# A change to a kernel

A Trainium2 kernel in Tile. Each change is traced through the code before it is run; then its result is given, and at the end why.

## The kernel

This version passes the check below. Parts that the changes do not touch are left out, as marked.

~~~python
from contextlib import ExitStack
import concourse.bass as bass
from concourse import mybir
from concourse.bass import ds
from concourse.masks import make_identity
from concourse._compat import with_exitstack
F32 = mybir.dt.float32
BF16 = mybir.dt.bfloat16
FP8 = mybir.dt.float8e4
I32 = mybir.dt.int32
I8 = mybir.dt.int8
AF = mybir.ActivationFunctionType
OP = mybir.AluOpType
AX = mybir.AxisListType
DVE = mybir.EngineType.DVE
PSUM = bass.MemoryType.PSUM
DRAM = bass.MemoryType.DRAM
L = 128
LE = 125
W = 128
R = 64
EXACT = 0x57 + 0.5
BIG = 1.0e30
LN_EPS = 1e-5
BN_EPS = 1e-5
SLOPE = 0.01
NBC = 8
# ... lines 28 to 31 left out
def tile_gnn_resnorm(ctx: ExitStack, tc, a, out, J):
    nc = tc.nc
    x_in, src, dst, xe_in = a["x"], a["src"], a["dst"], a["edge_attr_64"]
    N, D = x_in.shape
    E = src.shape[0]
    NB = -(-N // L)
    NP = NB * L
    NL = N - (NB - 1) * L
    LJ = LE * J
    S = E // LJ
    LJ2 = L * J
    S2 = -(-E // LJ2)
    LP2 = (E - (S2 - 1) * LJ2) // J
    EP = E // LE
    H = a["L2_gnn_attn_query"].shape[0]
    HD = D // H
    HID = a["L1_gnn_W1"].shape[1]
    CW = D + H
    NC = -(-NB // 2)
    assert E == S * LJ and E == (S2 - 1) * LJ2 + LP2 * J and L <= 2 * LP2
    assert J % 6 == 0 and D == 64 and CW == 68 and S <= 128 and 2 * R == 128 and 3 * HID <= 128 and N % L
    const = ctx.enter_context(tc.tile_pool(name="const", bufs=1))
    keep = ctx.enter_context(tc.tile_pool(name="keep", bufs=1))
    small = ctx.enter_context(tc.tile_pool(name="small", bufs=2))
    dram = ctx.enter_context(tc.tile_pool(name="dram", bufs=1, space=DRAM))
    ps_t = ctx.enter_context(tc.tile_pool(name="ps_t", bufs=2, space=PSUM))
    ps_m = ctx.enter_context(tc.tile_pool(name="ps_m", bufs=2, space=PSUM))
    ps_a = ctx.enter_context(tc.tile_pool(name="ps_a", bufs=2, space=PSUM))
    ps_0 = ExitStack()
    sums_in = [ps_0.enter_context(tc.tile_pool(name="ps_s0", bufs=1, space=PSUM))]
# ... lines 62 to 64 left out
    def chunks(n=NBC):
        return [(b, min(n, NB - b)) for b in range(0, NB, n)]
    x = keep.tile([L, NB, D], F32, name="x")
    nc.vector.memset(x[:, NB - 1, :], 0.0)
    for b0, nb in chunks():
# ... lines 70 to 79 left out
    def weights(name, v, eng=nc.sync):
        k, m = v.shape
        t = const.tile([128, 128 // k, m], F32, name="w_" + name)
        nc.vector.memset(t, 0.0)
        for i in range(128 // k):
            eng.dma_start(t[i * k:(i + 1) * k, i, :], v)
        return t
# ... lines 87 to 92 left out
    ident = const.tile([128, 128], F32, name="ident")
    make_identity(nc, ident)
    tab_d = dram.tile([NP, D], F32, name="tab_d")
    tabg_d = [dram.tile([NP, (HID, HID, D, D)[i]], F32, name=f"tabg_d{i}") for i in range(4)]
    tab2_d = dram.tile([NP, CW], F32, name="tab2_d")
# ... lines 98 to 101 left out
    adj_d = dram.tile([NC, L, NB * 2 * L], FP8, name="adj_d")
    tab = keep.tile([L, NB, CW], F32, name="tab")
    acc = keep.tile([128, NP + W], F32, name="acc")
    dis = keep.tile([L, NB], F32, name="dis")
    deg = keep.tile([L, 2 * NC], F32, name="deg")
    first = keep.tile([L, NB], I32, name="first")
    first2 = keep.tile([L, 2 * NC], I32, name="first2")
    dst_w = keep.tile([LE, S, J], F32, name="dst_w")
    bad4 = keep.tile([L, 4], F32, name="bad4")
    most_a = keep.tile([L, NC * L // QS], F32, name="most_a")
    acc_v = acc[:, 0:NP].rearrange("c (b p) -> c b p", p=L)
    win = keep.tile([1, 2, S], I32, name="win")
    slow = keep.tile([1, 1], I32, name="slow")
    def bc(v, n):
        return v[:L, None, :n].to_broadcast([L, NB, n])
    def per_node(v, n):
        return v[:, :, None].to_broadcast([L, NB, n])
    def features(v, b0, nb):
        c = v.shape[-1]
        g = 128 // c
        pt = ps_t.tile([128, NBC // 2, L], F32, name="pt")
        n = -(-nb // g)
# ... lines 124 to 136 stand in the diff
                             w[0:k * c, 0:k, :].rearrange("q b m -> q (b m)"), start=True, stop=True)
        return pm[:, 0:nb, :]
    def linear(v, w, evict):
        flying = None
        for b0, nb in chunks() + [(NB, 0)]:
            nxt = (features(v, b0, nb), b0, nb) if nb else None
            if flying:
                vT, b1, n = flying
                evict(products(vT, v.shape[-1], w, n), slice(b1, b1 + n))
            flying = nxt
    def from_acc(c, evict):
        for b0, nb in chunks(4):
            pm = ps_m.tile([L, 4, c], F32, name="pm")
            for i in range(nb):
                nc.tensor.matmul(pm[:, i, :], acc_v[0:c, b0 + i, :], ident[0:c, 0:c],
                                 start=True, stop=True)
            evict(pm[:, :nb, :], slice(b0, b0 + nb))
    def rstd(out_, in_, inv_n, eps):
        nc.vector.tensor_scalar(out_, in_, inv_n, eps, op0=OP.mult, op1=OP.add)
        nc.scalar.activation(out_, out_, AF.Sqrt)
# ... lines 157 to 172 stand in the diff
    pk = st0.enter_context(tc.tile_pool(name="pk", bufs=1))
    src_sb = pk.tile([LE, S, J], I32, name="src_sb")
    src_1 = pk.tile([LE, S1, J], I32, name="src_1")
    dst_h = pk.tile([LE, S, J], BF16, name="dst_h")
    dst_l = pk.tile([LE, S, J], BF16, name="dst_l")
    l0 = st0.enter_context(tc.tile_pool(name="l0", bufs=2))
    gp = st0.enter_context(tc.tile_pool(name="gp", bufs=3))
    ohp = st0.enter_context(tc.tile_pool(name="ohp", bufs=2))
    prep = ExitStack()
    pp = prep.enter_context(tc.tile_pool(name="pp", bufs=1))
    src_i = pp.tile([LE, S, J], I32, name="src_i")
    dst_i = pp.tile([LE, S, J], I32, name="dst_i")
    lo_i = pp.tile([LE, S, J], I32, name="lo_i")
    dig = pp.tile([LE, S, J], F32, name="dig")
    by_edge = "(s p j) -> p s j"
    d_f = dst.rearrange("(p i) -> p i", p=LE)
    ef = pp.tile([LE, EP], I32, name="ef")
    en = pp.tile([LE, EP], I32, name="en")
    sf = pp.tile([LE, EP], I32, name="sf")
    nc.scalar.dma_start(src_i[:, 0:S1], src[0:S1 * LJ].rearrange(by_edge, p=LE, j=J))
# ... lines 193 to 195 left out
    for b0, nb in chunks() + [(NB, 0)]:
        if nb:
            flying.append((b0, nb, features(x, b0, nb)))
        if len(flying) > 1 or not nb:
            b1, n, vT = flying.pop(0)
            bs = slice(b1, b1 + n)
# ... lines 202 to 209 left out
    ones = const.tile([128, 128], F32, name="ones")
# ... lines 211 to 214 left out
    iota_p = const.tile([128, 1], F32, name="iota_p")
    nc.gpsimd.iota(iota_p, pattern=[[0, 1]], base=0, channel_multiplier=1,
                   allow_small_or_imprecise_dtypes=True)
# ... lines 218 to 248 left out
    stack2 = const.tile([128, D], F32, name="stack2")
    for i in range(2):
        nc.vector.tensor_copy(stack2[i * D:(i + 1) * D, :], ident[i * D:(i + 1) * D, i * D:(i + 1) * D])
    stack3 = const.tile([3 * HID, HID], F32, name="stack3")
# ... lines 253 to 272 left out
        pe = ps_t.tile([S, LE], F32, name="pt")
# ... lines 274 to 280 left out
    pw = ps_t.tile([1, 2, S], F32, name="pt")
# ... lines 282 to 287 left out
    nc.vector.tensor_scalar(slow, most, 1.0, float(S), op0=OP.min, op1=OP.mult)
    pb = ps_t.tile([LE, S], F32, name="pt")
# ... lines 290 to 300 left out
    def gather(g, c, table, idx):
        n = idx.shape[0]
        for j in range(J):
            nc.gpsimd.indirect_dma_start(
                out=g[0:n, j, 0:c], out_offset=None, in_=table[:, :],
                in_offset=bass.IndirectOffsetOnAxis(ap=idx[:, j:j + 1], axis=0))
# ... lines 307 to 310 left out
    def at(t, s):
# ... lines 312 to 321 left out
    def row_of_edges(pool, v, s):
        n_i = pool.tile([LE, J], I32, name="n_i")
        nc.sync.dma_start(n_i, edges_of(v.rearrange("(e o) -> e o", o=1), s).rearrange("p j o -> p (j o)"))
        lo_i = pool.tile([LE, J], I32, name="lo_i")
        n_f = pool.tile([LE, J], F32, name="n_f")
        row_of(n_i, n_i, lo_i, n_f)
        return n_i
    JH = J // 2
    def one_hot(ohp, rel, j0, places):
        oh = ohp.tile([LE, JH, W], F32, name="oh")
# ... lines 332 to 334 left out
    def add_window(ohp, vals, c, rel, base, places=iota):
        pa = sums_in[-1].tile([c, W], F32, name="pa")
        for j0 in range(0, J, JH):
            oh = one_hot(ohp, rel, j0, places)
            for j in range(JH):
                nc.tensor.matmul(pa, vals[:, j0 + j, 0:c], oh[:, j, :], start=(j0 + j == 0),
                                 stop=(j0 + j == J - 1))
        span = acc[0:c, ds(base, W)]
        nc.vector.tensor_add(span, span, pa)
# ... lines 344 to 348 left out
    def windows(s, v, window, skip):
        rel = small.tile([LE, J], F32, name="rel")
        nc.vector.tensor_copy(rel, at(dst_w, s))
        first_n = first_of(s)
        i = slice(s, s + 1) if isinstance(s, int) else ds(s, 1)
        n_more = nc.values_load(win[0:1, 1, i], min_val=0, max_val=(N - 1) // W,
                                skip_runtime_bounds_check_because="destinations are nodes")
        if not skip:
            window(v, rel, first_n)
        with tc.For_i(0, n_more, 1) as w:
            nc.vector.tensor_scalar_add(rel, rel, -float(W))
            base = nc.s_assert_within(first_n + (w + 1) * W, 0, N - 1,
                                      skip_runtime_bounds_check_because="a window starts at a node")
            window(v, rel, base)
    def degrees(ohd, todo):
        count = ps_a.tile([L, NB], F32, name="pA")
        def products(i, o_h, o_l):
            for j in range(J):
                nc.tensor.matmul(count, o_h[:, j, :], o_l[:, j, :], start=(i + j == 0),
                                 stop=(i == len(todo) - 1 and j == J - 1))
        before = None
# ... lines 370 to 386 left out
        po = ps_t.tile([L, 2, NB], F32, name="pt")
# ... lines 388 to 410 left out
    def adjacency(adp, ohd):
# ... lines 412 to 416 left out
        def turn(c, slots):
            used = adp.tile([L, 2, R], BF16, name="used")
            nc.vector.tensor_tensor(used, deg[:, 2 * c:2 * c + 2, None].to_broadcast([L, 2, R]),
                                    iota_c[:L, None, 0:R].to_broadcast([L, 2, R]), op=OP.is_gt)
            nc.vector.tensor_mul(used, used, slots[:, :, :, 0])
            pt = ps_t.tile([128, 2, 128], BF16, name="pt")
            nc.tensor.transpose(pt[:, 0, 0:L], used.rearrange("p a r -> p (a r)"), ident_h[:L, :L])
            nc.tensor.transpose(pt[:, 1, 0:L], slots[:, :, :, 1].rearrange("p a r -> p (a r)"),
                                ident_h[:L, :L])
            hlT = adp.tile([128, 2, L], BF16, name="hlT")
            nc.vector.tensor_copy(hlT, pt[:, :, 0:L])
            return hlT
# ... lines 429 to 437 left out
        def products(c, q0, adj, o_h, o_l):
            for q1 in range(0, QS, 4):
                pA = ps_a.tile([L, 4, 2, NB], F32, name="pA")
                for q in range(4):
                    nc.tensor.matmul(pA[:, q].rearrange("p a l -> p (a l)"), o_h[:, q1 + q, :],
                                     o_l[:, q1 + q, :], start=True, stop=True)
                nc.scalar.copy(adj[:, :, :, q0 + q1:q0 + q1 + 4], pA.rearrange("p q a l -> p l a q"),
                               saturate=False)
# ... lines 446 to 454 left out
        for c in range(NC):
            adj = adp.tile([L, NB, 2, L], FP8, name="adj")
# ... lines 457 to 473 left out
    with st0:
# ... lines 475 to 484 left out
        def messages(s, xe, g, first_time, fill=lambda: None):
            we = l0.tile([LE, J, H], F32, name="we")
            def turned(k):
                pt = ps_t.tile([128, 3, LE], F32, name="pt")
# ... lines 489 to 496 left out
            for k in range(J // 6):
                if k + 1 < J // 6:
                    xTs.append(turned(k + 1))
                xT = xTs.pop(0)
                pm = ps_m.tile([LE, 3, 2 * CW], F32, name="pm")
                for i in range(3):
                    nc.tensor.matmul(pm[:, i, :], xT[:, i, :], w_bd_f, start=True, stop=True)
                fill()
                pv = pm.rearrange("p i (a c) -> p (i a) c", a=2)
                js = slice(6 * k, 6 * k + 6)
                nc.vector.tensor_add(g[:, js, :], g[:, js, :], pv[:, :, 0:D])
                if first_time:
                    nc.vector.tensor_copy(we[:, js, :], pv[:, :, D:CW])
            nc.scalar.activation(g, g, AF.Relu)
            if first_time:
                nc.sync.dma_start(edges_of(we_d, s), we)
            return g
        xes = [fetch_xe(i) for i in range(2)]
        got = xes[0], fetch_g(0)
        nc.sync.dma_start(src_i[:, S1:S], src[S1 * LJ:E].rearrange(by_edge, p=LE, j=J))
        nc.sync.dma_start(hl_d[0:E, :].rearrange("(p i) k -> p i k", p=LE), hl)
        nc.sync.dma_start(rows_d[E:E + R, :], zero)
        nc.sync.dma_start(hl_d[E:E + R, :], zero_h)
# ... lines 520 to 530 stand in the diff
        for i in range(2):
            nc.vector.tensor_copy(w_bd[i * D:(i + 1) * D, i, D:CW], we4[i * D:(i + 1) * D, :])
        w_bd_f = w_bd.rearrange("p a c -> p (a c)")
        row_of(src_sb, src_i, lo_i, dig)
        prep.close()
        linear(x, u_w1, lambda pm, bs: nc.vector.tensor_add(
            tab[:, bs, 0:D], pm, u_b[:L, None, :].to_broadcast([L, bs.stop - bs.start, D])))
        add0 = lambda v, rel, base: add_window(ohp, v, D, rel, base, iota_c[:, 0:W])
        with ExitStack() as st1:
            adp = st1.enter_context(tc.tile_pool(name="adp", bufs=2))
            ohd = st1.enter_context(tc.tile_pool(name="ohd", bufs=2))
            counting = degrees(ohd, list(range(S)))
            building = adjacency(adp, ohd)
            n_count = S // 5 + 1
            n_build = NC * L // QS + 2
            last, done = None, 0
            for s in range(S + 1):
                nxt = got if s == 0 else (xes[1], fetch_g(1)) if s == 1 else fetch(s) if s < S else None
                if s < n_count:
                    steps = [counting] * 5
                else:
                    upto = -(-n_build * (s - n_count + 1) // (S - n_count))
                    steps, done = [building] * (upto - done), upto
                def fill():
                    if steps:
                        next(steps.pop(), None)
                if last:
                    v = messages(s - 1, *last, True, fill)
                    add0(v, at(dst_w, s - 1), first_of(s - 1))
                while steps:
                    fill()
                last = nxt
            for _ in building:
                pass
            in_order.close()
        n_slow = nc.values_load(slow[0:1, 0:1], min_val=0, max_val=S,
                                skip_runtime_bounds_check_because="it is 0 or that by its making")
        with tc.For_i(0, n_slow, 1) as s:
            windows(s, messages(s, *fetch(s), False), add0, True)
    ps_0.close()
    ps_s = ctx.enter_context(tc.tile_pool(name="ps_s", bufs=2, space=PSUM))
    sums_in.append(ps_s)
# ... lines 573 to 585 stand in the diff
    bad1 = small.tile([L, 1], F32, name="bad1")
    nc.vector.tensor_reduce(bad1, bad4, AX.X, OP.max)
    pbad = ps_t.tile([1, L], F32, name="pt")
    nc.tensor.transpose(pbad, bad1, ident[:L, :L])
    bad_i = keep.tile([1, 1], I32, name="bad_i")
# ... lines 591 to 681 stand in the diff
    nc.vector.tensor_scalar_add(deg_m, deg[:, 0:NB], -0.5)
    with tc.tile_pool(name="gp2", bufs=4) as gp, tc.tile_pool(name="l2", bufs=4) as l2:
        def part_of(v, s):
            n = L if s < S2 - 1 else LP2
            return n, v[s * LJ2:s * LJ2 + n * J].rearrange("(p j) c -> p j c", j=J)
        def fetch2(s):
            we = gp.tile([L, J, H], F32, name="we")
            n, we_s = part_of(we_d, s)
            nc.scalar.dma_start(we[0:n], we_s)
            g = gp.tile([L, J, CW], F32, name="g")
            gather(g, CW, tab2_d, src2[0:n, s, :])
            return we, g
        def put(s, we, g):
            n, rows_s = part_of(rows_d, s)
            nc.vector.tensor_add(g[0:n, :, D:CW], g[0:n, :, D:CW], we[0:n])
            nc.sync.dma_start(rows_s, g[0:n])
        def fetch_runs(b):
            rows = l2.tile([L, R, CW], F32, name="rows")
            s = ends_in(b)
            runs(rows.rearrange("p r c -> p (r c)"), rows_d[0:(s + 1) * LJ2 if s < S2 - 1 else E + R, :],
                 first[:, b:b + 1])
            return rows
        def attention(b, rows):
            cap = l2.tile([L, R], F32, name="cap", bufs=2)
            nc.vector.tensor_scalar(cap, iota[:, 0:R], deg_m[:, b:b + 1], -BIG, op0=OP.subtract, op1=OP.mult)
            pA = ps_a.tile([L, 2, R, H], F32, name="pA")
            lg, ex = pA[:, 0], pA[:, 1]
            nc.vector.tensor_add(lg, rows[:, :, D:CW], q_c[:, b:b + 1, :].to_broadcast([L, R, H]))
            same = l2.tile([L, R, H], F32, name="same", bufs=2)
            nc.scalar.copy(same, lg)
            nc.vector.scalar_tensor_tensor(lg, same, SLOPE, lg, op0=OP.mult, op1=OP.max)
            nc.vector.tensor_tensor(lg, lg, cap[:, :, None].to_broadcast([L, R, H]), op=OP.min)
            mx = l2.tile([L, 1, H], F32, name="mx")
            nc.vector.tensor_reduce(mx[:, 0, :], lg.rearrange("p r h -> p h r"), AX.X, OP.max)
            nc.vector.tensor_scalar_max(mx, mx, -0.1 * BIG)
            nc.vector.tensor_sub(lg, lg, mx.to_broadcast([L, R, H]))
            nc.scalar.activation(ex, lg, AF.Exp)
# ... lines 719 to 725 stand in the diff
                nxt = fetch2(s) if s < S2 else None
                if flying:
                    put(s - 1, *flying)
                flying = nxt
                for d in fetched:
                    attention(*d)
                fetched = []
                while b < NB and ends_in(b) <= s - 1:
                    fetched.append((b, fetch_runs(b)))
                    b += 1
                    if len(fetched) == 2:
                        break
            while b < NB or fetched:
# ... lines 739 to 742 left out
    with tc.For_i(0, n_bad, 1), ExitStack() as st3:
        l2 = st3.enter_context(tc.tile_pool(name="l2s", bufs=1))
        def max_window(t, rel, base):
            lm = l2.tile([LE, H, W], F32, name="lm")
            part = l2.tile([LE, H, W], F32, name="part")
            for j0 in range(0, J, JH):
                oh = one_hot(l2, rel, j0, iota)
# ... lines 750 to 757 left out
            pt = ps_t.tile([W, H, LE], F32, name="pt")
# ... lines 759 to 762 left out
            px = ps_a.tile([H, W], F32, name="pA")
# ... lines 764 to 767 left out
        with tc.For_i(0, S, 1) as s:
# ... lines 769 to 771 left out
            nc.vector.tensor_copy(t, g[:, :, D:CW])
            windows(s, t, max_window, False)
        from_acc(H, lambda pm, bs: nc.vector.tensor_add(qs[:, bs, H:2 * H], pm, qs[:, bs, 0:H]))
        leaky(qs[:, :, H:2 * H], qs[:, :, H:2 * H])
        to_dram(tabq_d, qs, 2 * H)
        nc.vector.memset(acc[0:CW, :], 0.0)
        with tc.For_i(0, S, 1) as s:
            g = l2.tile([LE, J, CW], F32, name="g")
            nc.sync.dma_start(g, edges_of(rows_d, s))
            qd = l2.tile([LE, J, 2 * H], F32, name="qd")
            gather(qd, 2 * H, tabq_d, row_of_edges(l2, dst, s))
            lg = l2.tile([LE, J, H], F32, name="lg")
            nc.vector.tensor_add(lg, g[:, :, D:CW], qd[:, :, 0:H])
            leaky(lg, lg)
            nc.vector.tensor_sub(lg, lg, qd[:, :, H:2 * H])
            nc.scalar.activation(g[:, :, D:CW], lg, AF.Exp)
            hn = g[:, :, 0:D].rearrange("p j (h d) -> p j h d", h=H)
            nc.vector.tensor_mul(hn, hn, g[:, :, D:CW, None].to_broadcast([LE, J, H, HD]))
            windows(s, g, lambda v, rel, base: add_window(l2, v, CW, rel, base), False)
        def sums_of(pm, bs):
# ... lines 792 to 840 stand in the diff
    "L2_gnn_attn_edge", "L2_gnn_bias", "L3_gnn_W1", "L3_gnn_b1", "L3_gnn_gamma1", "L3_gnn_beta1",
    "L3_gnn_W2", "L3_gnn_b2", "L3_gnn_gamma2", "L3_gnn_beta2",
]
_EDGES_A_PARTITION = 30
def kernel(**inputs):
    import numpy as _np
    import concourse.bacc as _bacc
    import concourse.tile as _tile
    from concourse.bass_utils import run_bass_kernel_spmd as _run
    laid = {name: _np.ascontiguousarray(inputs[name]) for name in _INS}
# ... lines 851 to 854 left out
    for name, v in laid.items():
        arrays[f"in_{name}_dram"] = v
        args[name] = nc.dram_tensor(f"in_{name}_dram", v.shape, mybir.dt.from_np(v.dtype), kind="ExternalInput").ap()
    out = nc.dram_tensor("out_0_dram", laid["x"].shape, F32, kind="ExternalOutput").ap()
# ... lines 859 to 862 left out
~~~

## The check

Each version is built for the chip and then run in the instruction-level simulator with its race detector on. The run must end, and the outputs must be finite and agree with the reference within bounds. A version can fail by a data race, a semaphore race, a deadlock, NaN or inf, wrong values, a read of memory that it has not written, or a refusal by the build. The simulator fills memory that was never written with NaN and refuses most reads of bytes that still belong to an earlier tile. Tile gives a tile its slot at its first write; tiles of one tag take their slots in the order in which the code first writes them, while other ready work may be reordered; a deadlock over slots is found when the kernel is built. The race detector takes semaphore waits and drains, with what follows from them, as order. Queue order serves between TensorE's matmuls and transposes, except in the row-tile case below; on another engine it does not order a compute instruction's write after an earlier compute instruction's read, whatever the distance. It also counts as data races, when nothing orders them, two engines on one PSUM bank and 32-partition quadrant, reads included; two matmuls from different row tiles of one tiling mode into one bank and quadrant; and two Pool instructions in which different Q7 cores both read or both write the same 16 partitions, the cores being counted from each operand's start partition. A wait on an engine's compute instruction covers its earlier compute instructions. Most reads of SBUF or PSUM bytes last written under another tensor's name are refused, padding included.

## Change 1, to the kernel above

~~~diff
--- before.py
+++ after.py
@@ -124,13 +124,14 @@
         for i in range(n):
             k = min(g, nb - i * g)
             nc.tensor.transpose(pt[0:k * c, i, :], v[:, b0 + i * g:b0 + i * g + k, :].rearrange("p b c -> p (b c)"), ident)
-        k = min(g, nb) * c
         vT = small.tile([128, NBC // 2, L], F32, name="vT")
-        nc.scalar.copy(vT[0:k, :n, :], pt[0:k, :n, :])
+        for i0, n, k in ((0, nb // g, g * c), (nb // g, 1, nb % g * c)):
+            if n and k:
+                nc.scalar.copy(vT[0:k, i0:i0 + n, :], pt[0:k, i0:i0 + n, :])
         return vT
     def products(vT, c, w, nb):
         g, m = w.shape[1:]
-        pm = ps_m.tile([L, NBC, m], F32, name="pm")
+        pm = ps_m.tile([L, NBC if m <= D else NBC // 2, m], F32, name="pm")
         for i in range(-(-nb // g)):
             k = min(g, nb - i * g)
             nc.tensor.matmul(pm[:, i * g:i * g + k, :].rearrange("p b m -> p (b m)"), vT[0:k * c, i, :],
@@ -157,16 +158,43 @@
         nc.vector.reciprocal(out_, out_)
     def leaky(out_, in_):
         nc.vector.scalar_tensor_tensor(out_, in_, SLOPE, in_, op0=OP.mult, op1=OP.max)
-    def layernorm():
-        st = small.tile([L, NB], F32, name="st")
-        nc.vector.tensor_reduce(st, x, AX.X, OP.add)
+    def norm(v, sq):
+        nb = v.shape[1]
+        st = small.tile([L, NBC], F32, name="st")[:, 0:nb]
+        nc.vector.tensor_reduce(st, v, AX.X, OP.add)
         nc.vector.tensor_scalar_mul(st, st, 1.0 / D)
-        nc.vector.tensor_sub(x, x, per_node(st, D))
-        nc.scalar.activation(hb, x, AF.Square)
-        sv = small.tile([L, NB], F32, name="sv")
-        nc.vector.tensor_reduce(sv, hb, AX.X, OP.add)
-        rstd(sv, sv, 1.0 / D, LN_EPS)
-        nc.vector.tensor_mul(x, x, per_node(sv, D))
+        nc.vector.tensor_sub(v, v, st[:, :, None].to_broadcast([L, nb, D]))
+        nc.scalar.activation(sq, v, AF.Square)
+        yield
+        sv = small.tile([L, NBC], F32, name="sv")[:, 0:nb]
+        nc.vector.tensor_reduce(sv, sq, AX.X, OP.add)
+        nc.vector.tensor_scalar(sv, sv, 1.0 / D, LN_EPS, op0=OP.mult, op1=OP.add)
+        nc.scalar.activation(sv, sv, AF.Sqrt)
+        yield
+        nc.vector.reciprocal(sv, sv)
+        nc.vector.tensor_mul(v, v, sv[:, :, None].to_broadcast([L, nb, D]))
+        yield
+    def split(v, parts, rest):
+        nc.scalar.copy(parts[0], v)
+        yield
+        nc.vector.tensor_sub(rest, v, parts[0])
+        nc.scalar.copy(parts[1], rest)
+        yield
+        nc.vector.tensor_sub(rest, rest, parts[1])
+        nc.scalar.copy(parts[2], rest)
+        yield
+    END = object()
+    def advance(live):
+        for g in live[:]:
+            if next(g, END) is END:
+                live.remove(g)
+    def drive(gens, lag):
+        gens, live, t = list(gens), [], 0
+        while gens or live:
+            if gens and t % lag == 0:
+                live.append(gens.pop(0))
+            advance(live)
+            t += 1
     def to_dram(t_d, v, c):
         nc.sync.dma_start(t_d.rearrange("(p b) c -> p b c", p=L), v[:, :, 0:c])
     st0 = ExitStack()
@@ -520,11 +548,23 @@
         u_w2 = const.tile([D, D], F32, name="u_w2")
         nc.sync.dma_start(u_w2, uwT[D:2 * D, :])
         g1_w1, g1_w2 = weights("g1_w1", a["L1_gnn_W1"]), weights("g1_w2", a["L1_gnn_W2"])
-        g2_wn = weights("g2_wn", a["L2_gnn_W_node"])
+        g2_wn = const.tile([128, 2, CW + H], F32, name="g2_wn")
+        nc.vector.memset(g2_wn, 0.0)
+        wn2 = const.tile([128, D], F32, name="wn2")
+        for i in range(2):
+            nc.sync.dma_start(g2_wn[i * D:(i + 1) * D, i, 0:D], a["L2_gnn_W_node"])
+            nc.sync.dma_start(wn2[i * D:(i + 1) * D, :], a["L2_gnn_W_node"])
         g3_w = [weights("g3_w1", a["L3_gnn_W1"]), weights("g3_w2", a["L3_gnn_W2"])]
         g1_b1, g1_b2 = row("L1_gnn_b1", HID), row("L1_gnn_b2", D)
         a_q, a_k, g2_b = row("L2_gnn_attn_query", D), row("L2_gnn_attn_key", D), row("L2_gnn_bias", D)
         bn_p = [[row(f"L3_gnn_{n}{i}", D) for n in ("b", "gamma", "beta")] for i in (1, 2)]
+        wa2 = const.tile([128, D], F32, name="wa2")
+        wa4 = const.tile([128, H], F32, name="wa4")
+        for v, at_c in ((a_k, D), (a_q, CW)):
+            nc.vector.tensor_mul(wa2, wn2, v)
+            nc.vector.tensor_reduce(wa4, wa2.rearrange("p (h d) -> p h d", h=H), AX.X, OP.add)
+            for i in range(2):
+                nc.vector.tensor_copy(g2_wn[i * D:(i + 1) * D, i, at_c:at_c + H], wa4[i * D:(i + 1) * D, :])
         nc.vector.tensor_mul(we2, we2, a_e)
         we4 = const.tile([128, H], F32, name="we4")
         nc.vector.tensor_reduce(we4, we2.rearrange("p (h d) -> p h d", h=H), AX.X, OP.add)
@@ -573,13 +613,10 @@
     late = ctx.enter_context(tc.tile_pool(name="late", bufs=1))
     hb = late.tile([L, NB, D], F32, name="hb")
     den = late.tile([L, NB, H], F32, name="den")
-    for b0, nb in chunks():
-        pm = ps_m.tile([L, NBC, D], F32, name="pm")
-        for i in range(nb):
-            nc.tensor.matmul(pm[:, i, :], acc_v[0:D, b0 + i, :], u_w2, start=True, stop=True)
-        nc.vector.tensor_add(hb[:, b0:b0 + nb, :], pm[:, :nb, :], tab[:, b0:b0 + nb, 0:D])
-    nc.vector.scalar_tensor_tensor(x, hb, 0.0, x, op0=OP.max, op1=OP.add)
-    layernorm()
+    qs = late.tile([L, NB, 2 * H], F32, name="qs")
+    src2 = late.tile([L, S2, J], I32, name="src2")
+    ones_l = small.tile([L, L], F32, name="ones_l", bufs=1)
+    nc.vector.tensor_scalar(ones_l, iota_p[:, 0:1].to_broadcast([L, L]), float(NL), None, op0=OP.is_lt)
     nc.vector.tensor_reduce(bad4[:, 2:3], most_a, AX.X, OP.max)
     for i, most_ok in enumerate((0.5, R + 0.5, EXACT, 0.5)):
         nc.vector.tensor_scalar(bad4[:, i:i + 1], bad4[:, i:i + 1], most_ok, None, op0=OP.is_gt)
@@ -591,91 +628,170 @@
     nc.vector.tensor_reduce(bad_i, pbad, AX.X, OP.max)
     n_bad = nc.values_load(bad_i[0:1, 0:1], min_val=0, max_val=1,
                            skip_runtime_bounds_check_because="it is 0 or 1 by its making")
-    def scaled(pm, bs):
-        m = pm.shape[-1]
-        nc.vector.tensor_mul(tab[:, bs, 0:m], pm,
-                             dis[:, bs, None].to_broadcast([L, bs.stop - bs.start, m]))
-    def hb_of(c):
-        return hb.rearrange("p b c -> p (b c)")[:, 0:NB * c].rearrange("p (b c) -> p b c", c=c)
-    def split(c, parts):
-        rest = hb_of(c)
-        v = tab[:, :, 0:c]
-        for i, part in enumerate(parts):
-            nc.vector.tensor_copy(part, v)
-            if i < 2:
-                nc.vector.tensor_sub(rest, v, part)
-                v = rest
-    def aggregate(c, t_d):
-        o = hb_of(c)
-        with tc.tile_pool(name="ag", bufs=2) as ag:
-            if 3 * c <= 128:
-                three = ag.tile([L, NB, 3 * c], BF16, name="three", bufs=1)
-                split(c, [three[:, :, i * c:(i + 1) * c] for i in range(3)])
-                part, one, stack = three, None, stack3
-            else:
-                part = ag.tile([L, NB, 2 * c], BF16, name="three", bufs=1)
-                one, stack = ag.tile([L, NB, c], BF16, name="one", bufs=1), stack2
-                split(c, [part[:, :, 0:c], part[:, :, c:2 * c], one])
-            m = part.shape[-1]
-            for k in range(0, NC, 2):
-                nk = min(2, NC - k)
-                nb = min(2 * nk, NB - 2 * k)
-                w = nb * L // nk
-                adj = ag.tile([L, 2, NB, 2 * L], FP8, name="adj", bufs=3)
-                for i in range(nk):
-                    nc.sync.dma_start(adj[:, i].rearrange("p l q -> p (l q)").bitcast(I8), adj_d[k + i].bitcast(I8))
-                pa = ps_a.tile([m, 2, 2 * L], F32, name="pA")
-                def add(b, ps, v):
-                    nc.tensor.matmul(pa[ps, 0:nk, 0:w], v[:, b, :], adj[:, 0:nk, b, 0:w], start=(b == 0 and v is part),
-                                     stop=(b == NB - 1 and v is part))
-                for b in range(NB - 1):
-                    add(b, slice(0, m), part)
-                for b in range(NB if one is not None else 0):
-                    add(b, slice(b % 2 * c, b % 2 * c + c), one)
-                add(NB - 1, slice(0, m), part)
-                sa = ag.tile([m, 2, 2 * L], F32, name="sa")
-                nc.scalar.copy(sa[:, 0:nk, 0:w], pa[:, 0:nk, 0:w])
-                pm = ps_m.tile([L, 4, c], F32, name="pm")
-                for r in range(nb):
-                    nc.tensor.matmul(pm[:, r, :], sa[:, r // 2, r % 2 * L:(r % 2 + 1) * L], stack[0:m, 0:c],
-                                     start=True, stop=True)
-                bs = slice(2 * k, 2 * k + nb)
-                nc.vector.tensor_add(o[:, bs, :], pm[:, 0:nb, :], tab[:, bs, 0:c])
-        with tc.For_i(0, n_bad, 1), tc.tile_pool(name="ags", bufs=1) as ags:
-            to_dram(t_d, tab, c)
-            nc.vector.memset(acc[0:c, :], 0.0)
-            with tc.For_i(0, S, 1) as s:
-                g = ags.tile([LE, J, c], F32, name="g")
-                gather(g, c, t_d, row_of_edges(ags, src, s))
-                windows(s, g, lambda v, rel, base: add_window(ags, v, c, rel, base), False)
-            from_acc(c, lambda pm, bs: nc.vector.tensor_add(o[:, bs, :], pm, tab[:, bs, 0:c]))
-        nc.vector.tensor_mul(o, o, per_node(dis, c))
-        return o
-    src2 = late.tile([L, S2, J], I32, name="src2")
-    with tc.tile_pool(name="p2", bufs=1) as p2:
-        n2 = p2.tile([L, S2, J], I32, name="n2")
-        lo2 = p2.tile([L, S2, J], I32, name="lo2")
-        f2 = p2.tile([L, S2, J], F32, name="f2")
-        nc.scalar.dma_start(n2[:, 0:S2 - 1, :], src[0:(S2 - 1) * LJ2].rearrange("(s p j) -> p s j", p=L, j=J))
-        nc.scalar.dma_start(n2[0:LP2, S2 - 1, :], src[(S2 - 1) * LJ2:E].rearrange("(p j) -> p j", j=J))
-        nc.scalar.dma_start(n2[LP2:L, S2 - 1, :], src[E - (L - LP2) * J:E].rearrange("(p j) -> p j", j=J))
+    acc_x = acc[:, 0:NB * D].rearrange("p (b c) -> p b c", c=D)
+    hb_f = hb.rearrange("p b c -> p (b c)")
+    h_1, h_2 = (hb_f[:, i * NB * HID:(i + 1) * NB * HID].rearrange("p (b c) -> p b c", c=HID) for i in range(2))
+    def by_node(v, bs, n):
+        return v[:, bs, None].to_broadcast([L, bs.stop - bs.start, n])
+    def by_column(v, bs):
+        return v[:L, None, :].to_broadcast([L, bs.stop - bs.start, v.shape[-1]])
+    def scaled_parts(v, c, w, bs, turn, parts):
+        nb = bs.stop - bs.start
+        vT = turn(v, bs.start, nb)
+        yield
+        pm = products(vT, v.shape[-1], w, nb)
+        yield
+        nc.vector.tensor_mul(tab[:, bs, 0:c], pm, by_node(dis, bs, c))
+        yield from split(tab[:, bs, 0:c], [p[:, bs, :] for p in parts], hb_f[:, bs.start * c:bs.stop * c].rearrange(
+            "p (b c) -> p b c", c=c))
+    def three_parts(ag, c, name):
+        if 3 * c <= 128:
+            t = ag.tile([L, NB, 3 * c], BF16, name=name, bufs=1)
+            return t, None, [t[:, :, i * c:(i + 1) * c] for i in range(3)], stack3
+        t = ag.tile([L, NB, 2 * c], BF16, name=name, bufs=1)
+        one = ag.tile([L, NB, c], BF16, name="one", bufs=1)
+        return t, one, [t[:, :, 0:c], t[:, :, c:2 * c], one], stack2
+    def aggregate(ag, three, v, c, post, aside=lambda k: None):
+        part, one, _, stack = three
+        m = part.shape[-1]
+        live = []
+        def sums(pa, bs):
+            nb = bs.stop - bs.start
+            sa = ag.tile([m, 4 * L], F32, name="sa")
+            nc.scalar.copy(sa[:, 0:nb * L], pa.rearrange("m a q -> m (a q)")[:, 0:nb * L])
+            yield
+            pm = ps_m.tile([L, 4, c], F32, name="pm")
+            nc.tensor.matmul(pm[:, 0:nb, :], ident, v[:, bs, :], start=True, stop=False)
+            for r in range(nb):
+                nc.tensor.matmul(pm[:, r, :], sa[:, r * L:(r + 1) * L], stack[0:m, 0:c], start=False, stop=(r == nb - 1))
+            yield
+            yield from post(pm[:, 0:nb, :], bs)
+        for k in range(0, NC, 2):
+            nk = min(2, NC - k)
+            nb = min(2 * nk, NB - 2 * k)
+            w = nb * L // nk
+            adj = ag.tile([L, 2, NB, 2 * L], FP8, name="adj", bufs=3)
+            for i in range(nk):
+                nc.sync.dma_start(adj[:, i].rearrange("p l q -> p (l q)").bitcast(I8), adj_d[k + i].bitcast(I8))
+            pa = ps_a.tile([m, 2, 2 * L], F32, name="pA")
+            steps = 0
+            def add(b, ps, t):
+                nonlocal steps
+                nc.tensor.matmul(pa[ps, 0:nk, 0:w], t[:, b, :], adj[:, 0:nk, b, 0:w], start=(b == 0 and t is part),
+                                 stop=(b == NB - 1 and t is part))
+                steps += 1
+                if steps % 6 == 0:
+                    advance(live)
+            for b in range(NB - 1):
+                add(b, slice(0, m), part)
+            for b in range(NB if one is not None else 0):
+                add(b, slice(b % 2 * c, b % 2 * c + c), one)
+            add(NB - 1, slice(0, m), part)
+            live.append(sums(pa, slice(2 * k, 2 * k + nb)))
+            aside(k)
+        while live:
+            advance(live)
+    groups = [slice(b, b + n) for b, n in chunks(4)]
+    class Within:
+        def __init__(self, ag):
+            t = ag.tile([L, 2, NB, 2 * L], FP8, name="adj", bufs=3)
+            self.all = t.rearrange("p a l q -> p (a l q)").bitcast(F32)
+            self.at = {}
+        def tile(self, shape, dtype, name):
+            n = shape[1] * (shape[2] if len(shape) > 2 else 1)
+            i = self.at.setdefault(name, sum(D * J if k in ("g", "oh") else J for k in self.at))
+            v = self.all[0:shape[0], i:i + n].bitcast(dtype)
+            return v.rearrange("p (j c) -> p j c", j=shape[1]) if len(shape) > 2 else v
+    def general(ag, t_d, v, c, o, post):
+        ags = Within(ag)
+        to_dram(t_d, v, c)
+        nc.vector.memset(acc[0:c, :], 0.0)
+        with tc.For_i(0, S, 1) as s:
+            g = ags.tile([LE, J, c], F32, name="g")
+            gather(g, c, t_d, row_of_edges(ags, src, s))
+            windows(s, g, lambda v, rel, base: add_window(ags, v, c, rel, base), False)
+        from_acc(c, lambda pm, bs: nc.vector.tensor_add(o[:, bs, :], pm, v[:, bs, 0:c]))
+        for bs in groups:
+            for _ in post(o[:, bs, :], bs):
+                pass
+    ag1 = ExitStack()
+    ag = ag1.enter_context(tc.tile_pool(name="ag", bufs=2))
+    three_1, three_2 = three_parts(ag, HID, "three"), three_parts(ag, HID, "three2")
+    def squares(nb):
+        return ag.tile([L, NBC, D], F32, name="sq")[:, 0:nb, :]
+    def update(b0, nb):
+        bs = slice(b0, b0 + nb)
+        pu = ps_a.tile([L, NBC, D], F32, name="pA")
+        nc.tensor.matmul(pu[:, 0:nb, :], ident, tab[:, bs, 0:D], start=True, stop=False)
+        for i in range(nb):
+            nc.tensor.matmul(pu[:, i, :], acc_v[0:D, b0 + i, :], u_w2, start=False, stop=(i == nb - 1))
+        yield
+        nc.vector.scalar_tensor_tensor(x[:, bs, :], pu[:, 0:nb, :], 0.0, x[:, bs, :], op0=OP.max, op1=OP.add)
+        yield from norm(x[:, bs, :], squares(nb))
+        yield from scaled_parts(x, HID, g1_w1, bs, features, three_1[2])
+    def between(v, bs):
+        o = h_1[:, bs, :]
+        nc.vector.tensor_mul(o, v, by_node(dis, bs, HID))
+        nc.vector.tensor_add(o, o, by_column(g1_b1, bs))
+        nc.vector.scalar_tensor_tensor(h_2[:, bs, :], o, 0.0, by_node(dis, bs, HID), op0=OP.max, op1=OP.mult)
+        yield from split(h_2[:, bs, :], [p[:, bs, :] for p in three_2[2]], o)
+    def attention_table(v, bs):
+        nb = bs.stop - bs.start
+        nc.vector.tensor_mul(h_1[:, bs, :], v, by_node(dis, bs, HID))
+        yield
+        vT = features(h_1, bs.start, nb)
+        yield
+        pm = products(vT, HID, g1_w2, nb)
+        yield
+        nc.vector.tensor_add(acc_x[:, bs, :], pm, x[:, bs, :])
+        yield from norm(acc_x[:, bs, :], squares(nb))
+        vT = features(acc_x, bs.start, nb)
+        yield
+        pm = products(vT, D, g2_wn, nb)
+        yield
+        nc.scalar.copy(tab[:, bs, :], pm[:, :, 0:CW])
+        nc.scalar.copy(qs[:, bs, 0:H], pm[:, :, CW:CW + H])
+        yield
+        nc.scalar.dma_start(tab2_d.rearrange("(p b) c -> p b c", p=L)[:, bs, :], tab[:, bs, :])
+    def sources(k):
+        if k != 4:
+            return
+        n = S2 * J
+        n2, lo2, f2 = (acc[:, i * n:(i + 1) * n].rearrange("p (s j) -> p s j", j=J) for i in range(3))
+        n2, lo2 = n2.bitcast(I32), lo2.bitcast(I32)
+        nc.sync.dma_start(n2[:, 0:S2 - 1, :], src[0:(S2 - 1) * LJ2].rearrange("(s p j) -> p s j", p=L, j=J))
+        nc.sync.dma_start(n2[0:LP2, S2 - 1, :], src[(S2 - 1) * LJ2:E].rearrange("(p j) -> p j", j=J))
+        nc.sync.dma_start(n2[LP2:L, S2 - 1, :], src[E - (L - LP2) * J:E].rearrange("(p j) -> p j", j=J))
         row_of(src2, n2, lo2, f2)
-    linear(x, g1_w1, scaled)
-    h1 = aggregate(HID, tabg_d[0])
-    nc.vector.tensor_add(h1, h1, bc(g1_b1, HID))
-    nc.vector.scalar_tensor_tensor(tab[:, :, 0:HID], h1, 0.0, per_node(dis, HID), op0=OP.max, op1=OP.mult)
-    h1 = aggregate(HID, tabg_d[1])
-    def residual(pm, bs):
-        nc.vector.tensor_add(x[:, bs, :], x[:, bs, :], pm)
-    nc.vector.tensor_add(x, x, bc(g1_b2, D))
-    linear(h1, g1_w2, residual)
-    layernorm()
-    linear(x, g2_wn, lambda pm, bs: nc.scalar.copy(tab[:, bs, 0:D], pm))
-    qs = keep.tile([L, NB, 2 * H], F32, name="qs")
-    for v, o in ((a_k, tab[:, :, D:CW]), (a_q, qs[:, :, 0:H])):
-        nc.vector.tensor_mul(hb, tab[:, :, 0:D], bc(v, D))
-        nc.vector.tensor_reduce(o, hb.rearrange("p b (h d) -> p b h d", h=H), AX.X, OP.add)
-    to_dram(tab2_d, tab, CW)
+        nc.vector.tensor_add(x, x, bc(g1_b2, D))
+    with tc.manual_schedule():
+        drive((update(*c) for c in chunks()), 2)
+        aggregate(ag, three_1, tab[:, :, 0:HID], HID, between, sources)
+    with tc.For_i(0, n_bad, 1):
+        general(ag, tabg_d[0], tab, HID, h_1, between)
+    with tc.manual_schedule():
+        aggregate(ag, three_2, h_2, HID, attention_table)
+    with tc.For_i(0, n_bad, 1):
+        general(ag, tabg_d[1], h_2, HID, h_1, attention_table)
+    ag1.close()
+    nc.vector.scalar_tensor_tensor(x, acc_x, 2.0, bc(g2_b, D), op0=OP.mult, op1=OP.add)
+    def after(bs):
+        nb = bs.stop - bs.start
+        d = den[:, bs, :]
+        nc.vector.tensor_scalar_max(d, d, 1.0 / BIG)
+        nc.vector.reciprocal(d, d)
+        v = acc_x[:, bs, :]
+        nc.vector.tensor_mul(v.rearrange("p b (h d) -> p b h d", h=H), hb[:, bs, :].rearrange(
+            "p b (h d) -> p b h d", h=H), d[:, :, :, None].to_broadcast([L, nb, H, HD]))
+        nc.vector.tensor_add(v, v, x[:, bs, :])
+        at_c = NB * D + bs.start // 4 % 2 * NBC * D
+        yield from norm(v, acc[:, at_c:at_c + nb * D].rearrange("p (b c) -> p b c", c=D))
+        vT = features(acc_x, bs.start, nb)
+        yield
+        pm = products(vT, D, g3_w[0], nb)
+        yield
+        nc.vector.tensor_mul(tab[:, bs, 0:D], pm, by_node(dis, bs, D))
+    groups2 = groups[:-2] + [slice(groups[-2].start, NB)]
     q_c = ps_s.tile([L, NB, H], F32, name="pa")
     nc.vector.tensor_copy(q_c, qs[:, :, 0:H])
     deg_m = small.tile([L, NB], F32, name="deg_m", bufs=1)
@@ -719,7 +835,18 @@
             hn = rows[:, :, 0:D].rearrange("p r (h d) -> p r h d", h=H)
             nc.vector.tensor_mul(hn, hn, ex[:, :, :, None].to_broadcast([L, R, H, HD]))
             nc.vector.tensor_reduce(den[:, b, :], ex.rearrange("p r h -> p h r"), AX.X, OP.add)
-            nc.vector.tensor_reduce(hb[:, b, :], rows[:, :, 0:D].rearrange("p r c -> p c r"), AX.X, OP.add)
+            if b < NB - 3:
+                nc.vector.tensor_reduce(hb[:, b, :], rows[:, :, 0:D].rearrange("p r c -> p c r"), AX.X, OP.add)
+            else:
+                pm = ps_m.tile([L, 4, D], F32, name="pm")
+                for r in range(0, R, 4):
+                    nc.tensor.matmul(pm, ident, rows[:, r:r + 4, 0:D], start=(r == 0), stop=(r + 4 == R))
+                nc.vector.tensor_reduce(hb[:, b, :], pm.rearrange("p r c -> p c r"), AX.X, OP.add)
+            if b + 1 == groups2[len(after_done)].stop:
+                after_done.append(b)
+                for _ in after(groups2[len(after_done) - 1]):
+                    pass
+        after_done = []
         with tc.manual_schedule():
             flying, fetched, b = None, [], 0
             for s in range(S2 + 2):
@@ -792,49 +919,102 @@
             nc.scalar.copy(hb[:, bs, :], pm[:, :, 0:D])
             nc.scalar.copy(den[:, bs, :], pm[:, :, D:CW])
         from_acc(CW, sums_of)
-    nc.vector.tensor_scalar_max(den, den, 1.0 / BIG)
-    nc.vector.reciprocal(den, den)
-    num = hb.rearrange("p b (h d) -> p b h d", h=H)
-    nc.vector.tensor_mul(num, num, den[:, :, :, None].to_broadcast([L, NB, H, HD]))
-    nc.vector.tensor_add(hb, hb, bc(g2_b, D))
-    nc.vector.tensor_add(hb, hb, x)
-    nc.vector.tensor_add(x, x, hb)
-    layernorm()
-    NS = 7
-    ones_l = small.tile([L, L], F32, name="ones_l", bufs=1)
-    nc.vector.tensor_scalar(ones_l, iota_p[:, 0:1].to_broadcast([L, L]), float(NL), None, op0=OP.is_lt)
-    def over_nodes(o, v):
-        assert NB % NS == 0
-        pm = ps_m.tile([L, NS, D], F32, name="pm")
-        nc.tensor.matmul(pm, ones, v[:, 0:NS, 0:D], start=True, stop=False)
-        nc.tensor.matmul(pm[:, NS - 1:NS], ones_l, v[:, NB - 1:NB, 0:D], start=False, stop=False)
-        nc.tensor.matmul(pm[:, 0:NS - 1], ones, v[:, NB - NS:NB - 1, 0:D], start=False, stop=False)
-        for b in range(NS, NB - NS, NS):
-            nc.tensor.matmul(pm, ones, v[:, b:b + NS, 0:D], start=False, stop=(b + 2 * NS == NB))
-        nc.vector.tensor_reduce(o, pm.rearrange("p b c -> p c b"), AX.X, OP.add)
-        nc.vector.tensor_scalar_mul(o, o, 1.0 / N)
-    v = x
-    for i in range(2):
-        bias, gamma, beta = bn_p[i]
-        linear(v, g3_w[i], scaled)
-        h = aggregate(D, tabg_d[2 + i])
-        nc.vector.tensor_add(h, h, bc(bias, D))
-        mu = small.tile([L, D], F32, name="mu")
-        over_nodes(mu, h)
-        nc.vector.tensor_sub(h, h, bc(mu, D))
-        nc.scalar.activation(tab[:, :, 0:D], h, AF.Square)
-        rs = small.tile([L, D], F32, name="rs")
-        over_nodes(rs, tab)
-        rstd(rs, rs, 1.0, BN_EPS)
-        nc.vector.tensor_mul(h, h, bc(gamma, D))
-        nc.vector.tensor_mul(h, h, bc(rs, D))
-        nc.vector.tensor_add(h, h, bc(beta, D))
-        leaky(h, h)
-        v = h
-    nc.vector.tensor_add(x, x, h)
-    layernorm()
-    nc.sync.dma_start(out[0:N - NL, :].rearrange("(b p) c -> p b c", p=L), x[:, 0:NB - 1, :])
-    nc.sync.dma_start(out[N - NL:N, :], x[0:NL, NB - 1, :])
+        for bs in groups2:
+            for _ in after(bs):
+                pass
+    with tc.tile_pool(name="ag3", bufs=2) as ag:
+        three = three_parts(ag, D, "three")
+        stat = ag.tile([L, 2, D], F32, name="stat", bufs=1)
+        shift = ag.tile([L, 2, D], F32, name="shift", bufs=1)
+        by_feature = ag.tile([128, 2], F32, name="by_feature", bufs=1)
+        def sums_for(bias):
+            ps_1, ps_2 = (ps_s.tile([L, 4, D], F32, name="pa") for _ in range(2))
+            def post(v, bs):
+                h = hb[:, bs, :]
+                first_one, nb = bs.start == 0, bs.stop - bs.start
+                nc.vector.tensor_mul(h, v, by_node(dis, bs, D))
+                if first_one:
+                    nc.vector.tensor_add(h, h, by_column(bias, bs))
+                    pm = ps_m.tile([L, 4, D], F32, name="pm")
+                    nc.tensor.matmul(pm, ones, h, start=True, stop=True)
+                    yield
+                    nc.vector.tensor_reduce(shift[:, 0, :], pm.rearrange("p b c -> p c b"), AX.X, OP.add)
+                    nc.vector.tensor_scalar_mul(shift[:, 0, :], shift[:, 0, :], -1.0 / (4 * L))
+                    nc.vector.tensor_add(shift[:, 1, :], shift[:, 0, :], bias[:L, :])
+                nc.vector.tensor_add(h, h, by_column(shift[:, 0 if first_one else 1, :], bs))
+                sq = ag.tile([L, 4, D], F32, name="sq")[:, 0:nb, :]
+                nc.scalar.activation(sq, h, AF.Square)
+                yield
+                lhsT = ones_l if bs.stop == NB else ones
+                stop = bs.stop == NB
+                nc.tensor.matmul(ps_1[:, 0:nb, :], lhsT, h, start=first_one, stop=stop)
+                nc.tensor.matmul(ps_2[:, 0:nb, :], lhsT, sq, start=first_one, stop=stop)
+                yield
+                if bs.stop == NB:
+                    for i, p in enumerate((ps_1, ps_2)):
+                        nc.vector.tensor_reduce(stat[:, i, :], p.rearrange("p b c -> p c b"), AX.X, OP.add)
+            return post
+        def scale_of(gamma, beta):
+            nc.vector.tensor_scalar_mul(stat, stat, 1.0 / N)
+            m2 = ag.tile([L, D], F32, name="m2")
+            nc.vector.tensor_mul(m2, stat[:, 0, :], stat[:, 0, :])
+            nc.vector.tensor_sub(stat[:, 1, :], stat[:, 1, :], m2)
+            nc.vector.tensor_scalar_max(stat[:, 1, :], stat[:, 1, :], 0.0)
+            rstd(m2, stat[:, 1, :], 1.0, BN_EPS)
+            two = ag.tile([1, 2, 2, D], F32, name="two")
+            nc.vector.tensor_mul(m2, m2, gamma[:L, :])
+            nc.vector.tensor_mul(stat[:, 0, :], stat[:, 0, :], m2)
+            for i in range(2):
+                nc.vector.tensor_copy(two[:, 0, i, :], m2[0:1, :])
+                nc.vector.tensor_sub(two[:, 1, i, :], beta[0:1, :], stat[0:1, 0, :])
+            pf = ps_t.tile([128, 2], F32, name="pt")
+            for i in range(2):
+                nc.tensor.matmul(pf[:, i:i + 1], two[:, i].rearrange("o a c -> o (a c)"), ones[0:1, 0:1],
+                                 start=True, stop=True)
+            nc.vector.tensor_copy(by_feature, pf)
+        def normed(v, b0, nb):
+            pt = ps_t.tile([128, NBC // 2, L], F32, name="pt")
+            n = -(-nb // 2)
+            for i in range(n):
+                k = min(2, nb - i * 2)
+                nc.tensor.transpose(pt[0:k * D, i, :], v[:, b0 + i * 2:b0 + i * 2 + k, :].rearrange("p b c -> p (b c)"),
+                                    ident)
+            k = min(2, nb) * D
+            vT = small.tile([128, NBC // 2, L], F32, name="vT")
+            t = vT[0:k, :n, :]
+            nc.scalar.activation(t, pt[0:k, :n, :], AF.Identity, bias=by_feature[0:k, 1:2], scale=by_feature[0:k, 0:1])
+            leaky(t, t)
+            return vT
+        def last(b0, nb):
+            bs = slice(b0, b0 + nb)
+            vT = normed(hb, b0, nb)
+            yield
+            pm = products(vT, D, ident.rearrange("p (a c) -> p a c", a=2), nb)
+            yield
+            v = x[:, bs, :]
+            nc.vector.tensor_add(v, v, pm)
+            yield from norm(v, ag.tile([L, NBC, D], F32, name="sq")[:, 0:nb, :])
+            if bs.stop < NB:
+                nc.sync.dma_start(out[b0 * L:bs.stop * L, :].rearrange("(b p) c -> p b c", p=L), v)
+            else:
+                assert nb == 1
+                nc.sync.dma_start(out[b0 * L:N, :], x[0:NL, b0, :])
+        for i in range(2):
+            bias, gamma, beta = bn_p[i]
+            with tc.manual_schedule():
+                if i == 0:
+                    drive((split(tab[:, bs, 0:D], [p[:, bs, :] for p in three[2]], hb[:, bs, :])
+                           for bs in (slice(b, b + n) for b, n in chunks())), 1)
+                    nc.scalar.copy(x, acc_x)
+                else:
+                    drive((scaled_parts(hb, D, g3_w[1], slice(b, b + n), normed, three[2]) for b, n in chunks()), 2)
+                aggregate(ag, three, tab[:, :, 0:D], D, sums_for(bias))
+            with tc.For_i(0, n_bad, 1):
+                general(ag, tabg_d[2 + i], tab, D, hb, sums_for(bias))
+            with tc.manual_schedule():
+                scale_of(gamma, beta)
+                if i == 1:
+                    drive((last(*c) for c in chunks()), 2)
 _INS = [
     "x", "src", "dst", "edge_attr_64", "L0_gnn_M_b", "L0_gnn_U_b", "L1_gnn_W1", "L1_gnn_b1", "L1_gnn_W2",
     "L1_gnn_b2", "L2_gnn_W_node", "L2_gnn_W_edge", "L2_gnn_attn_query", "L2_gnn_attn_key",
~~~

### Trace

1. The hunks in order.
- `features`: the `pt` to `vT` copy is split into full groups and a remainder.
- `products`: `pm` gets NBC//2 rows when m > D.
- `layernorm` becomes the generator `norm`; next to it stand the generator `split` and the plain functions `advance` and `drive`, which step the generators; tags `st`, `sv` are [L, NBC].
- `g2_wn` becomes [128, 2, 72]; new `wn2`, `wa2`, `wa4`.
- `qs`, `src2`, `ones_l` move up.
- `aggregate` is rewritten: `sums` with an identity matmul into `pm`, class `Within` aliasing an `adj` tile, `update` in `ps_a`, `acc_x` aliasing `acc`, `after`, `groups2`.
- `attention`: the last three blocks are reduced on TensorE; `after` is called per group.
- Layer 3: pool `ag3`, `ps_1`/`ps_2` in `ps_s`, `scale_of`, `normed`, `last`.

2. Shapes. The input sizes are not printed. The old code asserts `NB % NS == 0` with NS = 7, and `last` has `assert nb == 1`, so the change expects NB % 8 == 1. NB = 49 is the smallest value meeting both and is used below: NC = 25, `chunks()` ends with (48, 1), `groups` has 13 slices, the last 48:49, `groups2` ends with 44:49. HID: `3 * HID <= 128`, and `h_1`, `h_2` take 2·NB·HID of NB·64 columns, so HID ≤ 32; `features` with g = 128//c fits 32.

3. `features`. For c = 64, nb = 1: the pairs are (0, 0, 128), skipped, and (0, 1, 64), copied. For nb = 5 (in `after`): (0, 2, 128) and (2, 1, 64), exactly the regions the three transposes wrote. For c = 32, nb = 4: (0, 1, 128). The remainder group closes the nb = 5 case.

4. `normed` keeps the old single copy, `pt[0:k, :n, :]`. It is called with `chunks()` only: nb = 8 gives k = 128, n = 4, all written; nb = 1 gives k = 64, n = 1, written. No unwritten PSUM is read.

5. `products` with `g2_wn`: m = 72, `pm` [L, 4, 72] is 1152 bytes, inside one bank; callers pass nb ≤ 4. With `g3_w[0]` and nb = 5, m = 64 gives 8 rows, 2048 bytes, one bank. The folded columns: `wa4` holds W·a_k per head, written to columns 64:68, and W·a_q to 68:72, matching the removed reductions. This needs `row` to fill 128 partitions; its body is left out, and `bc` slices `v[:L]` with L = 128.

6. Accumulation in `update` and `sums`. The identity matmul has `start=True` and writes all nb rows, setting their bits; the later `start=False` matmuls add on those columns. By the Trainium skill, "PSUM — Partial Sum Buffer", a `first_mm` matmul in the same bank and quadrant clears those bits, as does a PE transpose of 1- or 2-byte elements there, and each live tile has its own bank. `pu` is 8·64·4 = 2048 bytes. The identity matmul uses 128 rows and the `acc_v[0:D]` ones 64 rows: different tiling modes, and the 64-row ones all start at partition 0, so no two row tiles of one mode meet.

7. PSUM total: `ps_t`, `ps_m`, `ps_a`, `ps_s` at two banks each, eight. Can `ps_1`, `ps_2` (both `pa` slots) block? `q_c` is last read in `attention`, earlier. `sums_for` inside the `For_i` block creates its pair before `general`, whose `add_window` also takes `pa` tiles; slots come at first write, which is in `post`, after the inner loop. The outer pair is fully read by the `stat` reduction before the loop. No cycle.

8. Does `sums` read unwritten PSUM in the last trip? k = 24: nk = 1, nb = 1, w = 128; `pa[:, 0, 0:128]` is written and the flat `[0:128]` read. Other trips: nk = 2, nb = 4, w = 256, flat 512 columns all written. Closed by the arithmetic.

9. Slot order in `aggregate`. Each k has 49 adds (98 in layer 3), so 8 advances between appends (16 in layer 3). `sums` copies `pa` at its first advance, inside k+2, before k+4 reuses that slot. `attention_table` has about eleven yields plus two, so at most two chains overlap, offset by eight steps; each `pm`, `vT`, `sq`, `st`, `sv` is consumed one or two steps after its write, within two slots. In `drive(..., 2)`, `st` lives in one step, `sv` and `sq` over two, with starts two steps apart. Every reader is written before the tile that needs its slot.

10. Scratch overlaps. In `update`, `rest` is `hb_f[bs.start*32 : bs.stop*32]`, the `h_1` area; `between` writes `h_1` only after the drive ends. `sources` uses `acc[:, 0:3n]` at k = 4, after `update`'s reads of `acc_v`, and before `acc_x` is written in the second aggregate. `x + b2` follows the features of `x`. The squares scratch in `after` ends at 3136 + 512 + 320 = 3968 columns, below NP + W = 6400. `x = 2·acc_x + g2_b`, then `v + x`, equals the old `x + (hb + b + x)`.

11. Batch-norm sums in `post`. The line is `lhsT = ones_l if bs.stop == NB else ones`, applied to the whole group. Is masking the whole last group right? With `groups` ending in 48:49, nb = 1, so `ones_l` masks only the padded block, and rows ≥ NL drop out of `ps_1[:, 0]`. Columns 1:4 keep earlier sums, all written by the first group. The shift is added to every node, so mean and variance of the shifted values are consistent: `two[:, 1] = beta − mean·scale` is applied to the shifted `hb`. Are `shift` writes ordered before the next group's read in program order? They come one advance after the first `post` step, far before the next chain starts. With NB % 8 == 1, NB % 4 == 1 follows, so this closes.

12. Operands. `nc.vector.tensor_sub(rest, v, parts[0])` has two SBUF inputs at partition 0. The evictions take one PSUM input each. The `pf` matmuls write one fp32 column each with `start=True`; the second clears bits, not data. `activation` with pointer scale and bias reads `by_feature`, written by `scale_of` of the previous stage. The padded rows stay finite: `den` is clamped before the reciprocal, and `norm` adds LN_EPS.

13. `Within`. Offsets: g 0, then n_i 1920, lo_i 1950, n_f 1980, oh 2010, ending at 2010 + 15·128 = 3930 of 6272 words. `row_of_edges` returns before `gather` writes `g`, and all views carry one tile name. Whether `n_bad` is 0 depends on inputs not printed. Each new name starts behind the words counted for the names before it, so the offsets do not overlap.

14. SBUF. `ag` holds three `adj` slots of 25088 bytes (75 KiB), two `three` tiles of 9408 bytes, `sa` and `sq` 8 KiB; the old pool held the same `adj` slots and one `three`, and `ags` and `p2` are gone. `ag3` adds about 6 KiB of small tiles. The total cannot be formed without E.

15. Weighing. No certain fault appears in the printed lines. The riskiest new access is the read of `pt` for the five-block group in `after`, closed by the `(nb // g, 1, nb % g * c)` copy; next come slot order under `tc.manual_schedule()` and SBUF space, neither shown to fail. The forecast is a pass, with a build refusal or slot deadlock as the residual risk.

Verdict before the run: it passes the check (chance of passing: 62 in 100).

### Result

The version passed the check. It also gave the right result on a Trainium2 chip.

## Why change 1 passed

A near version read memory that it had not written, or went out of bounds:

~~~text
RuntimeError: Attempt to read data for psum tensor pt_29542 (id: 1760) accessed memory that's potentially conflicting with
  - pt_19837 (line 122, id: 1492)
~~~

From that version to this one:

~~~diff
--- before.py
+++ after.py
@@ -125,7 +125,8 @@
             k = min(g, nb - i * g)
             nc.tensor.transpose(pt[0:k * c, i, :], v[:, b0 + i * g:b0 + i * g + k, :].rearrange("p b c -> p (b c)"), ident)
-        k = min(g, nb) * c
         vT = small.tile([128, NBC // 2, L], F32, name="vT")
-        nc.scalar.copy(vT[0:k, :n, :], pt[0:k, :n, :])
+        for i0, n, k in ((0, nb // g, g * c), (nb // g, 1, nb % g * c)):
+            if n and k:
+                nc.scalar.copy(vT[0:k, i0:i0 + n, :], pt[0:k, i0:i0 + n, :])
         return vT
     def products(vT, c, w, nb):
~~~

The weakest place is the PSUM-to-SBUF copy in `features`, reached from the new `after` with the merged last group `slice(groups[-2].start, NB)`. If NB % 8 == 1, as `assert nb == 1` in `last` requires, that group has five blocks. With c = 64, g = 2 and n = 3, the transposes write `pt[0:128, 0]`, `pt[0:128, 1]` and only `pt[0:64, 2]`.

The near version copied `pt[0:k, :n, :]` with `k = min(g, nb) * c` = 128. It therefore read partitions 64 to 127 of slice 2, which this tile never wrote. The message fits: a read of `pt_29542` conflicts with `pt_19837`, an earlier tile of the same tag. The message does not name the call; among the printed calls of `features` only `after` passes a five-block group, since the others pass eight, four or one.

The deciding rule is the check's own: most reads of bytes that still belong to an earlier tile are refused, and this copy's was. The loop over `((0, nb // g, g * c), (nb // g, 1, nb % g * c))` copies (0, 2, 128) and (2, 1, 64), exactly what was written.

The old copy stood in the starting kernel, and its form remains in `normed`. There the groups come from `chunks()` with nb = 8 or 1, so no partial slice follows a full one. `products` reads only `vT[0:k * c, i, :]`, so the stale rows would likely not have reached a result on a chip (not run).

The trace in hindsight. Step 3 decided it: for nb = 5 the copies (0, 2, 128) and (2, 1, 64) match the transposes, and step 4 showed why `normed` is safe without the split. One count in step 9 is false: "about eleven yields" in `attention_table` is nine (three, then three in `norm`, then three); with the two in `sums` the chain has eleven, and two chains still overlap at most. Two sizes in step 14 are also off: three slots of 25088 bytes are 73.5 KiB, not 75, and the small tiles of `ag3` come to about 7.5 KiB, not 6, because tag `sq` is sized to its larger [L, NBC, D] use in `last`. NB = 49 and HID = 32 were inferred, not printed, and the figures in steps 8 to 14 rest on them. Step 5 rested on the left-out `row`. The result settles SBUF space and slot order under `tc.manual_schedule()`; it does not show whether the `n_bad` path through `Within` ran.

To carry over. When a change gives a helper a new group size, here five blocks packed two to a transpose, compare the partitions and slices that its PSUM eviction reads with those that the transposes wrote for the partial last slice.
